# A change to a kernel

A Trainium2 kernel in raw Bass. Each change is traced through the code before it is run; then its result is given, and at the end why.

## The inputs

From the reference program:

~~~python
kernel_name = 'mk_conv_attn_hybrid_d2_conv_nchw256_r4_12e807'
~~~

The reference program's inputs, by name, type and shape:

~~~text
x: float32 [4, 64, 16, 16]
L0_conv_w1: float32 [16, 64]
L0_conv_gamma: float32 [16]
L0_conv_beta: float32 [16]
L0_conv_mean: float32 [16]
L0_conv_var: float32 [16]
L0_conv_w2: float32 [196, 16]
L0_conv_b2: float32 [196]
L0_conv_wp: float32 [64, 64]
L1_attn_Wq: float32 [64, 512]
L1_attn_Wk: float32 [64, 512]
L1_attn_Wv: float32 [64, 512]
L1_attn_Wo: float32 [512, 64]
L1_ffn_Wr: float32 [64, 8]
L1_ffn_br: float32 [8]
L1_ffn_W1: float32 [8, 64, 128]
L1_ffn_b1: float32 [8, 128]
L1_ffn_W2: float32 [8, 128, 64]
L1_ffn_b2: float32 [8, 64]
L1_ffn_gamma: float32 [64]
L1_ffn_beta: float32 [64]
~~~

## The kernel

This version passes the check below. Parts that the changes do not touch are left out, as marked.

~~~python
from contextlib import ExitStack
import concourse.bass as bass
from concourse import mybir
F32 = mybir.dt.float32
BF16 = mybir.dt.bfloat16
U32 = mybir.dt.uint32
ALU = mybir.AluOpType
ACT = mybir.ActivationFunctionType
AX = mybir.AxisListType
P = 128
B, C, H, W = 4, 64, 16, 16
HW = H * W
BH = B // 2
TOK = P
NS = HW // TOK
NT = BH * NS * 2
NQ = BH * NS
K = 7
PAD = K // 2
GC = 16
G = C // GC
CR = C // 4
QUAD = 32
GPAIR = QUAD // GC
HP = H // 2
WINR = K + 1
TAP0 = 2 * W - 1
TAPS = TAP0 + P + 1
EDGES = [*range(PAD), *range(W - PAD, W)]
YBLK = 4
WB = W // YBLK
YROWS = [(1, 1), (1, 2), (1, 3), None, (2, 1), (2, 2), (3, 1)]
PART1, PART2, PART3 = slice(0, 4 * CR), slice(4 * CR, 6 * CR), slice(6 * CR, 7 * CR)
BIAS0 = 7 * CR
GRP = C // 2
HEADS = 8
EXP = 8
FF = 128
TOPK = 2
CAPACITY = -(-B * HW * 5 // (4 * EXP))
EPS = 1e-5
BANK = 512
NBANK = 8
F_BN, F_MASK, F_W1, F_PICK = 0, 4, 6, 6 + 2 * CR
F_GROUP = F_PICK + 4 * CR
F_END = F_GROUP + P
C_ID, C_BLK, C_MEAN = 0, P, 2 * P
C_ROW = C_MEAN + 1
C_HALF = C_ROW + C
C_SIGN = C_HALF + B
C_OFFS = C_SIGN + B * TOPK
C_END = C_OFFS + B * TOPK
HH = HEADS // 2
VC = C + 1
WARM = {"start": 7, "stats": 2, "bands": 1, "norm1": 3, "gram": 1, "scores": 1,
        "deviations": 4, "softmax": 1, "values": 1, "m": 2, "output": 2, "norm2": 1,
        "logits": 2, "loads": 3, "scaled": 2, "two_best": 3, "choice": 2, "expert": 1, "sample": 2, "norm3": 5}
CHUNKS = [
    ("gn0", "V"), ("gn1", "V"), ("y", "A"), ("x0", "A"), ("x1", "A"), ("x2", "A"), ("ys0", "V"), ("ys1", "V"), ("ys2", "V"), ("ys3", "V"), ("x3", "A"),
    ("w0", "V"), ("w1", "V"), ("w2", "A"), ("w3", "A"), ("w4", "V"), ("w5", "A"), ("w6", "V"), ("w7", "A"),
    ("t0", "O"), ("t1", "O"), ("t2", "O"), ("t3", "O"), ("d0", "V"), ("d1", "V"), ("d2", "V"), ("d3", "V"),
    ("gram", "V"), ("eT", "A"), ("gq0", "V"), ("gq1", "A"), ("gm", "V"), ("attn0", "V"), ("attn1", "V"), ("rows", "A"), ("avar", "A"),
    ("o0", "O"), ("o1", "O"), ("v00", "V"), ("v01", "V"), ("v10", "V"), ("v11", "V"), ("m", "V"), ("o2", "O"), ("o3", "O"),
    ("t2T", "A"), ("fsum", "V"), ("fT", "A"), ("logits", "V"), ("loads", "V"),
    ("h0", "A"), ("h1", "A"), ("h2", "A"), ("h3", "A"), ("gates", "V"), ("h4", "A"), ("h5", "A"),
    ("h6", "A"), ("h7", "A"), ("ffn0", "V"), ("ffn1", "V"), ("ffn2", "V"), ("ffn3", "V"), ("nT0", "V"), ("nT1", "V"),
]
INDEX = {name: j for j, (name, _) in enumerate(CHUNKS)}
FIRST = [(t, k, l) for t in range(BH) for l in range(2) for k in range(TOPK)]
E_ACT = [("product", 0), ("product", 1), ("read", 0), ("root", 0), ("product", 2), ("read", 1), ("apply", 0), ("root", 1),
         ("product", 3), ("read", 2), ("apply", 1), ("root", 2), ("read", 3), ("apply", 2), ("root", 3), ("apply", 3)]
E_DVE = [("product", 0), ("product", 1), ("stats", 0), ("moments", 0), ("product", 2), ("invert", 0), ("shift", 0), ("stats", 1),
         ("apply", 0), ("moments", 1), ("product", 3), ("invert", 1), ("shift", 1), ("stats", 2), ("apply", 1), ("moments", 2),
         ("invert", 2), ("shift", 2), ("stats", 3), ("apply", 2), ("moments", 3), ("invert", 3), ("shift", 3), ("apply", 3)]
def reads_until(j):
    return sum(1 for _, r in CHUNKS[:j + 1] if r == CHUNKS[j][1])
def build(nc, d, out):
    with ExitStack() as ctx:
        def sb(name, shape, dt=F32):
            return ctx.enter_context(nc.sbuf_tensor(name, shape, dt))
        def sem(name):
            return ctx.enter_context(nc.semaphore(name))
# ... lines 83 to 93 left out
        sign_of = consts[0:B, C_SIGN:C_SIGN + B * TOPK]
        offs_of = consts[0:B, C_OFFS:C_OFFS + B * TOPK]
# ... lines 96 to 112 left out
        fw1 = sb("fw1", [P, EXP, FF])
        fw2 = sb("fw2", [P, EXP, C])
        fb1T = sb("fb1T", [P, EXP])
        fb2 = sb("fb2", [P, EXP, C])
# ... lines 117 to 124 left out
        taps = sb("taps", [P, G, 1 + len(EDGES), TAPS], BF16)
# ... lines 126 to 143 left out
        wqs = sb("wqs", [P, HEADS])
        wqm = sb("wqm", [P, HEADS])
        wqc = sb("wqc", [P, HEADS * C])
        wks = sb("wks", [P, HEADS, 2])
        wkm = sb("wkm", [P, HEADS, 2])
        prob = sb("prob", [P, HEADS, BH, C])
# ... lines 150 to 156 left out
        fsm = sb("fsm", [P, B])
        rt = sb("rt", [B, 3, EXP])
        rsc = sb("rsc", [B, EXP])
        rs = sb("rs", [B, 8])
        top = sb("top", [B, 8])
        topi = sb("topi", [B, 8], U32)
        pick = sb("pick", [B, TOPK], U32)
        etop = sb("etop", [B, TOPK])
        gdiag = sb("gdiag", [B, B * TOPK])
        gate = sb("gate", [P, B, TOPK])
        w1s = sb("w1s", [P, BH, TOPK, FF])
        w2s = sb("w2s", [P, B, TOPK, C])
        b2s = sb("b2s", [P, B, C])
        h = sb("h", [P, B, TOPK, HW])
        fb = sb("fb", [P, NT, C])
        u = sb("u", [P, NT, C])
        n = sb("n", [P, NT, C])
        res = sb("res", [P, BH, HW])
        norms = {k: (sb(k + "_st", [P, NT, 6]), sb(k + "_mv", [P, NT, 2]), sb(k + "_sd", [P, NT]), sb(k + "_nb", [P, NQ])) for k in "efn"}
        ps = ctx.enter_context(nc.psum_tensor("ps", [P, NBANK, BANK], F32))
        def bank(name):
            return ps[:, INDEX[name] % NBANK, :]
        written = sem("psum_written")
        read_v = sem("psum_read_by_vector")
        read_a = sem("psum_read_by_scalar")
        read_o = sem("psum_sums_read_by_scalar")
        v_seq = sem("vector_steps")
        dma = {k: sem("loaded_" + k) for k in ("const", "x", "xg", "front", "w2", "wp", "wq", "wk", "wv", "wo", "wr", "w_ffn", "fb1", "fb2", "gb", "br")}
        stored = sem("stored")
        const = {k: sem("made_" + k) for k in ("wk", "wks", "taps", "gram", "m", "xp", "ones", "eps", "zeros", "bias_rows")}
        made = {k: sem("done_" + k) for k in (
            "taps", "e", "wqs", "wks", "wqm", "wkm", "wqc", "wkc", "prob", "f", "gate", "w1s", "w2s", "b2s", "n", "bn_std", "e_g", "e_nb", "attn_in", "f_g", "n_g",
            "e_rs", "f_rs", "n_rs", "f_nb", "n_nb", "attn_out", "e_var", "e_std", "f_var", "f_std", "n_var", "n_std", "result",
            "tap_parts", "score_deviations_inverted", "row_sums_inverted", "residual_bias", "values_weighted", "group_variances", "group_deviations", "products_read_by_scalar",
            "gram_read_by_scalar", "scores_squared", "score_deviations", "m_read_by_scalar",
            "exp_first", "row_sum_inverted", "scaled_first_softmax", "two_best", "exp_second", "gate_difference", "gate_tanh",
            "gate_rows", "choice", "channel_moments",
            "bn_scale_shift", "reduction_parts", "w2_first", "w2_rest", "w2_second", "group_scales", "score_sums")}
        block = ctx.enter_context(nc.Block())
        def wait_chunk(eng, name):
            eng.wait_ge(written, INDEX[name] + 1)
        def wait_read(eng, name):
            j = INDEX[name]
            eng.wait_ge({"V": read_v, "A": read_a, "O": read_o}[CHUNKS[j][1]], reads_until(j))
        def involution_reads(eng, copy, names, read):
            for name in names:
                wait_chunk(eng, name)
                src = bank(name)
                i = int(name[1:])
                if name[0] == "x":
                    t_, q = divmod(4 * i, HP)
                    copy(xw[:, t_, q:q + 4, :], src).then_inc(read, 1)
                else:
                    g, w0 = i % G, 8 * (i // G)
                    copy(wt[:, :, :, :, :, g, w0:w0 + 8].rearrange("p l t q r w -> p (l t q) r w"),
                         src.rearrange("p (w r q) -> p q r w", w=8, r=2)).then_inc(read, 1)
        def read_product(eng, copy, i, quads, done):
            t_, s = divmod(i, NS)
            wait_chunk(eng, f"d{i}")
            for q in quads:
                r = slice(q * QUAD, (q + 1) * QUAD)
                g = q * GPAIR % G
                ins = copy(dsb[r, :, t_, 8 * s:8 * s + 8, :].rearrange("p g h w -> p h g w"),
                           bank(f"d{i}")[r, :].rearrange("p (h g w) -> p h g w", h=8, g=G)[:, :, g:g + GPAIR, :])
            ins.then_inc(done, 1)
        def choice(eng, b):
            return nc.values_load_multi_w_load_instructions(
                pick[b:b + 1, :], engines=[eng.engine], min_val=0, max_val=EXP - 1,
                skip_runtime_bounds_check_because="pick keeps the low three bits only, so it is below EXP")[1]
        def edge_taps(copy, v, done):
            w = EDGES[v - 1]
            lo, hi = max(0, PAD - w), min(K, W + PAD - w)
            at = TAP0 - PAD
            dst = taps[:, :, v, at:at + K * W].rearrange("p g (i j) -> p g i j", j=W)[:, :, :, lo:hi]
            copy(dst, w2c[:, :, :, lo:hi]).then_inc(done, 1)
        def high_half(ap):
            return ap.bitcast(BF16).rearrange("p (n two) -> p n two", two=2)[:, :, 1]
        @block.sync
        def _(sp):
            sp.dma_start(front[:, :], d["front"]).then_inc(dma["front"], 16)
            sp.dma_start(w2r[:, :], d["w2r"]).then_inc(dma["w2"], 16)
            sp.dma_start(x[:, :, :], d["x"].rearrange("(t u) c h w -> (u c) t (h w)", t=BH)).then_inc(dma["x"], 16)
            sp.dma_start(wpg[:, :, :, :], d["wpg"]).then_inc(dma["wp"], 16)
            for l in range(2):
                sp.dma_start(wq[l * C:(l + 1) * C, :], d["L1_attn_Wq"]).then_inc(dma["wq"], 16)
            sp.wait_ge(const["wk"], 1)
            for l in range(2):
                sp.dma_start(wk[l * C:(l + 1) * C, :, l, :], d["L1_attn_Wk"].rearrange("c (h e) -> c h e", h=HEADS)).then_inc(dma["wk"], 16)
            sp.dma_start(wvT[:, :, :], d["wvT"]).then_inc(dma["wv"], 16)
            sp.dma_start(fb1T[:, :], d["b1T"]).then_inc(dma["fb1"], 16)
            sp.dma_start(wo[:, :, :], d["wo"]).then_inc(dma["wo"], 16)
            for l in range(2):
                sp.dma_start(gb[l * C:(l + 1) * C, 0:1], d["L1_ffn_gamma"].rearrange("(c o) -> c o", o=1)).then_inc(dma["gb"], 16)
                sp.dma_start(gb[l * C:(l + 1) * C, 1:2], d["L1_ffn_beta"].rearrange("(c o) -> c o", o=1)).then_inc(dma["gb"], 16)
            for l in range(2):
                sp.dma_start(fw1[l * C:(l + 1) * C, :, :], d["L1_ffn_W1"].rearrange("e c f -> c e f")).then_inc(dma["w_ffn"], 16)
            sp.dma_start(fw2[:, :, :], d["L1_ffn_W2"].rearrange("e f j -> f e j")).then_inc(dma["w_ffn"], 16)
            for i in range(BH):
                sp.wait_ge(made["result"], i + 1)
# ... lines 256 to 258 left out
        def _(pool):
            def zero(ap, name):
                return pool.memset(ap, 0.0).then_inc(const[name], 1)
            zero(xp[:, :, 0:PAD, :], "xp")
            zero(xp[:, :, PAD + H:, :], "xp")
# ... lines 264 to 266 left out
            for l in range(2):
                pool.dma_start(wr[l * C:(l + 1) * C, :], d["L1_ffn_Wr"]).then_inc(dma["wr"], 16)
            pool.dma_start(br[:, :], d["L1_ffn_br"].rearrange("(o e) -> o e", o=1)).then_inc(dma["br"], 16)
            pool.dma_start(fb2[:, :, :], d["L1_ffn_b2"].rearrange("(o e) j -> o e j", o=1).broadcast_to([P, EXP, C])).then_inc(dma["fb2"], 16)
            pool.wait_ge(made["tap_parts"], 1)
            pool.wait_ge(const["taps"], 2)
            for v in (1, 2, 5):
                edge_taps(pool.tensor_copy, v, made["taps"])
            zero(gram[:, :, :], "gram")
            zero(m[:, :, :, :], "m")
            pool.wait_ge(made["wks"], 2)
            pool.tensor_scalar(wkm[:, :, :], wks[:, :, :], 1.0 / C, None, ALU.mult).then_inc(made["wkm"], 1)
            pool.wait_ge(made["wkm"], 1)
            for l in range(2):
                half = slice(l * C, (l + 1) * C)
                pool.tensor_tensor(wk[half, :, l, :], wk[half, :, l, :], wkm[half, :, l].unsqueeze(2).to_broadcast([C, HEADS, C]), ALU.subtract).then_inc(made["wkc"], 1)
            pool.wait_ge(made["wkc"], 2)
            pool.wait_ge(made["wqs"], 1)
            pool.tensor_scalar(wqm[:, :], wqs[:, :], 1.0 / C, None, ALU.mult).then_inc(made["wqm"], 1)
            pool.wait_ge(made["wqm"], 1)
            pool.tensor_tensor(wqc[:, :].rearrange("p (h d) -> p h d", h=HEADS), wq[:, :].rearrange("p (h d) -> p h d", h=HEADS),
                               wqm[:, :].unsqueeze(2).to_broadcast([P, HEADS, C]), ALU.subtract).then_inc(made["wqc"], 1)
            pool.wait_ge(made["f"], NQ)
            pool.wait_ge(made["f_g"], NQ)
            for i in range(BH):
                pool.wait_ge(made["b2s"], i + 1)
                pool.tensor_tensor(fb[:, 4 * i:4 * i + 4, :].rearrange("p (s l) c -> p s (l c)", s=NS), f[:, 4 * i:4 * i + 4, :].rearrange("p (s l) c -> p s (l c)", s=NS),
                                   b2s[:, 2 * i:2 * i + 2, :].rearrange("p l c -> p (l c)").unsqueeze(1).to_broadcast([P, NS, P]), ALU.add).then_inc(made["residual_bias"], 1)
        @block.scalar
        def _(act):
            act.dma_start(xg[:, :], d["x"].rearrange("b (g r) h w -> (b g) (r h w)", r=2)).then_inc(dma["xg"], 16)
            act.dma_start(consts[:, :], d["consts"]).then_inc(dma["const"], 16)
            act.preload_act_table(ACT.Sqrt)
            def copy(dst, src):
                return act.activation(dst, src, ACT.Copy)
            def root(k, i):
                _, mv, sd, _ = norms[k]
                act.wait_ge(made[k + "_var"], i + 1)
                act.activation(sd[:, 2 * i:2 * i + 2], mv[:, 2 * i:2 * i + 2, 1], ACT.Sqrt, bias=eps[:, :]).then_inc(made[k + "_std"], 1)
            def apply(k, dst, src, i):
                _, _, sd, nb = norms[k]
                j = 2 * i + 1
                act.wait_ge(made[k + "_nb"], i + 1)
                act.activation(dst[:, j, :], src[:, j, :], ACT.Identity, scale=sd[:, j:j + 1], bias=nb[:, i:i + 1]).then_inc(made[k + "_g"], 1)
            def read_input(i):
                act.wait_ge(made["attn_in"], i + 1)
                copy(t[:, 2 * i:2 * i + 2, :], bank(f"t{i}")[:, 0:P]).then_inc(read_o, 1)
            def read_output(i):
                act.wait_ge(made["attn_out"], i + 1)
                copy(t2[:, 2 * i:2 * i + 2, :], bank(f"o{i}")[:, 0:P]).then_inc(read_o, 1)
            act.wait_ge(const["eps"], 1)
            act.wait_ge(dma["front"], 16)
            act.activation(bn_t[:, 0:1], bnv[:, 3:4], ACT.Sqrt, bias=eps[:, :]).then_inc(made["bn_std"], 1)
            act.wait_ge(made["channel_moments"], 1)
            act.activation(gd[:, 0:1], gmv[:, 1:2], ACT.Sqrt, bias=eps[:, :]).then_inc(made["group_deviations"], 1)
            act.wait_ge(dma["w2"], 16)
            copy(w2a[:, :], w2r[:, :]).then_inc(made["w2_first"], 1)
# ... lines 324 to 327 left out
            act.activation(yf[:, :, :, :], bank("y").rearrange("p (o v) -> p o v", v=P)[:, 0, :].rearrange("p (q r w) -> p w r q", r=2, w=WB), ACT.Relu,
                           bias=bn_t[:, 5:6], scale=bn_t[:, 6:7]).then_inc(read_a, 1)
            act.wait_ge(made["tap_parts"], 1)
            act.wait_ge(const["taps"], 2)
            for v in (3, 4, 6):
                edge_taps(copy, v, made["taps"])
            involution_reads(act, copy, [c for c, r in CHUNKS[INDEX["x0"]:INDEX["w7"] + 1] if r == "A"], read_a)
            for step, i in E_ACT:
# ... lines 336 to 341 left out
                else:
                    apply("e", e, t, i)
            act.wait_ge(const["gram"], 1)
            wait_chunk(act, "gram")
            copy(gram[C:, :, C:], bank("gram")[C:, 0:BH * P].rearrange("p (t q) -> p t q", t=BH)[:, :, C:]).then_inc(made["gram_read_by_scalar"], 1)
            wait_chunk(act, "eT")
            copy(eT[:, :, :], bank("eT")).then_inc(read_a, 1)
            wait_chunk(act, "gq1")
            copy(gq[:, :, HH:, :], bank("gq1").rearrange("p (t h e) -> p t h e", t=BH, h=HH)).then_inc(read_a, 1)
            for i in range(2):
                wait_chunk(act, f"attn{i}")
                act.activation(asq[:, HH * i:HH * (i + 1), :, :], bank(f"attn{i}"), ACT.Square).then_inc(made["scores_squared"], 1)
            wait_chunk(act, "rows")
            act.activation(rsq[:, :, :, :], bank("rows")[0:C, 0:HEADS * BH * 2], ACT.Square).then_inc(read_a, 1)
            wait_chunk(act, "avar")
            act.activation(asd[:, :, :], bank("avar")[:, 0:HEADS * BH], ACT.Sqrt, bias=eps[:, :]).then_inc(read_a, 1)
            act.preload_act_table(ACT.Exp)
            for i in range(2):
                wait_read(act, f"attn{i}")
                act.activation(prob[:, HH * i:HH * (i + 1), :, :], ac[:, HH * i:HH * (i + 1), :, :], ACT.Exp).then_inc(made["prob"], 1)
            act.preload_act_table(ACT.Sqrt)
            act.wait_ge(const["m"], 1)
            wait_chunk(act, "m")
            copy(m[C:, :, 1, :], bank("m")[C:, 0:BH * C].rearrange("p (t j) -> p t j", t=BH)).then_inc(made["m_read_by_scalar"], 1)
# ... lines 366 to 376 left out
            act.wait_ge(dma["gb"], 64)
            wait_chunk(act, "t2T")
            act.activation(t2T[:, :, :], bank("t2T"), ACT.Identity, bias=gb[:, 1:2]).then_inc(read_a, 1)
            wait_read(act, "logits")
            act.activation(rt[:, 0, :], bank("logits")[0:B, 0:EXP], ACT.Exp, bias=rs[:, 0:1], accum_out=rs[:, 1:2]).then_inc(made["exp_first"], 1)
            wait_chunk(act, "fT")
            copy(fT[:, :, :], bank("fT")).then_inc(read_a, 1)
            act.wait_ge(made["scaled_first_softmax"], 1)
            act.activation(rt[:, 2, :], rt[:, 1, :], ACT.Exp, accum_out=rs[:, 3:4]).then_inc(made["exp_second"], 1)
            act.wait_ge(made["two_best"], 1)
            act.activation(etop[:, :], top[:, 0:TOPK], ACT.Exp).then_inc(made["exp_second"], 1)
            act.preload_act_table(ACT.Gelu)
            act.wait_ge(made["choice"], 1)
            chosen = [choice(act, b) for b in range(2)]
            act.wait_ge(made["gate_difference"], 1)
            act.activation(rs[:, 6:7], rs[:, 5:6], ACT.Tanh, scale=rs[:, 4:5]).then_inc(made["gate_tanh"], 1)
            act.wait_ge(dma["fb1"], 16)
            for i, (t_, k, l) in enumerate(FIRST):
                b = 2 * t_ + l
                if i == 4:
                    chosen += [choice(act, b) for b in range(2, B)]
                wait_chunk(act, f"h{i}")
                act.activation(h[:, b, k, :], bank(f"h{i}")[:, 0:HW], ACT.Gelu, bias=fb1T[:, bass.ds(chosen[b][k], 1)]).then_inc(read_a, 1)
            act.preload_act_table(ACT.Sqrt)
            root("n", 0)
            root("n", 1)
            apply("n", n, u, 0)
            root("n", 2)
            apply("n", n, u, 1)
            root("n", 3)
            apply("n", n, u, 2)
            apply("n", n, u, 3)
        @block.vector
        def _(dve):
            steps = [0]
            def mark(ins):
                steps[0] += 1
                ins.then_inc(v_seq, 1)
            def after_mark():
                dve.wait_ge(v_seq, steps[0])
            def link(ins):
                mark(ins)
                after_mark()
            def newton(cases):
                for r, _, tmp in cases:
                    ins = dve.tensor_tensor(tmp, r, r, ALU.mult)
                link(ins)
                for _, v, tmp in cases:
                    ins = dve.scalar_tensor_tensor(tmp, tmp, -0.5, v, ALU.mult, ALU.mult)
                link(ins)
                for r, _, tmp in cases:
                    ins = dve.scalar_tensor_tensor(r, tmp, 1.5, r, ALU.add, ALU.mult)
                link(ins)
            counted = {}
            def stats(k, src, i):
                for j in (2 * i, 2 * i + 1):
                    ins = dve.bn_stats(norms[k][0][:, j, :], src[:, j, :])
                mark(ins)
                counted[k, i] = steps[0]
            def moments(k, i):
                st, mv, _, _ = norms[k]
                dve.wait_ge(v_seq, counted[k, i])
                dve.bn_aggr(mv[:, 2 * i, :], st[:, 2 * i, :])
                dve.bn_aggr(mv[:, 2 * i + 1, :], st[:, 2 * i + 1, :]).then_inc(made[k + "_var"], 1)
            def invert(k, i):
                sd = norms[k][2][:, 2 * i:2 * i + 2]
                dve.wait_ge(made[k + "_std"], i + 1)
                dve.reciprocal(sd, sd).then_inc(made[k + "_rs"], 1)
            def shift(k, i):
                _, mv, sd, nb = norms[k]
                j = 2 * i + 1
                dve.wait_ge(made[k + "_var"], i + 1)
                dve.wait_ge(made[k + "_rs"], i + 1)
                dve.scalar_tensor_tensor(nb[:, i:i + 1], mv[:, j, 0:1], -1.0, sd[:, j:j + 1], ALU.mult, ALU.mult).then_inc(made[k + "_nb"], 1)
            def apply(k, dst, src, i, tiles=1):
                _, mv, sd, _ = norms[k]
                dve.wait_ge(made[k + "_var"], i + 1)
                dve.wait_ge(made[k + "_rs"], i + 1)
                for j in range(2 * i, 2 * i + tiles):
                    ins = dve.tensor_scalar(dst[:, j, :], src[:, j, :], mv[:, j, 0:1], sd[:, j:j + 1], ALU.subtract, ALU.mult)
                ins.then_inc(made[k], 1)
            def add_output(i):
                dve.wait_ge(made["residual_bias"], i // NS + 1)
                wait_chunk(dve, f"ffn{i}")
                dve.tensor_tensor(u[:, 2 * i:2 * i + 2, :].rearrange("p i c -> p (i c)"), bank(f"ffn{i}")[:, 0:P],
                                  fb[:, 2 * i:2 * i + 2, :].rearrange("p i c -> p (i c)"), ALU.add).then_inc(read_v, 1)
            dve.memset(eps[:, :], EPS).then_inc(const["eps"], 1)
            dve.memset(zeros[:, :], 0.0).then_inc(const["zeros"], 1)
            dve.memset(ones[:, :], 1.0).then_inc(const["ones"], 1)
            dve.memset(yc[7 * CR - CR:, :, :, :, :], 1.0).then_inc(const["bias_rows"], 1)
            dve.memset(taps[:, G // 2:, :, :], 0.0).then_inc(const["taps"], 1)
            dve.wait_ge(dma["xg"], 16)
            link(dve.bn_stats(gst[:, :], xg[:, :]))
            dve.bn_aggr(gmv[:, :], gst[:, :]).then_inc(made["channel_moments"], 1)
            dve.wait_ge(dma["front"], 16)
            mark(dve.tensor_scalar(bn_t[:, 1:2], bnv[:, 3:4], EPS, None, ALU.add))
            dve.wait_ge(made["bn_std"], 1)
            mark(dve.reciprocal(bn_t[:, 2:3], bn_t[:, 0:1]))
            dve.wait_ge(made["channel_moments"], 1)
            mark(dve.tensor_scalar(gd[:, 1:2], gmv[:, 1:2], EPS, None, ALU.add))
            dve.tensor_scalar(gs[:, 0:1], gmv[:, 0:1], -2.0, None, ALU.mult).then_inc(made["group_scales"], 1)
            dve.wait_ge(made["group_deviations"], 1)
            link(dve.reciprocal(gd[:, 2:3], gd[:, 0:1]))
# ... lines 480 to 501 left out
            dve.tensor_copy(taps[:, :, 0, at:at + K * W].rearrange("p g (i j) -> p g i j", j=W)[:, :, :, 0:K], w2c[:, :, :, :]).then_inc(made["taps"], 1)
# ... lines 503 to 516 left out
            dve.wait_ge(dma["wk"], 32)
            dve.reduce_sum(wqs[:, :], wq[:, :].rearrange("p (h e) -> p h e", h=HEADS), AX.X).then_inc(made["wqs"], 1)
            dve.wait_ge(const["wks"], 1)
            for l in range(2):
                r = slice(l * C, (l + 1) * C)
                dve.reduce_sum(wks[r, :, l], wk[r, :, l, :], AX.X).then_inc(made["wks"], 1)
            for step, i in E_DVE:
                if step == "product":
# ... lines 525 to 534 left out
                else:
                    apply("e", e, t, i)
            dve.wait_ge(const["gram"], 1)
            wait_chunk(dve, "gram")
            gr_ps = bank("gram")[:, 0:BH * P].rearrange("p (t q) -> p t q", t=BH)
# ... lines 540 to 547 left out
            wait_read(dve, "avar")
            dve.reciprocal(ar[:, :, :], asd[:, :, :]).then_inc(made["score_deviations_inverted"], 1)
            dve.wait_ge(made["score_deviations_inverted"], 1)
            for i in range(2):
                dve.tensor_tensor(ac[:, HH * i:HH * (i + 1), :, :], bank(f"attn{i}").rearrange("p (h t e) -> p h t e", h=HH, t=BH),
                                  ar[:, HH * i:HH * (i + 1), :].unsqueeze(3).to_broadcast([P, HH, BH, C]), ALU.mult).then_inc(read_v, 1)
            for i in range(2):
                wait_chunk(dve, f"v{i}1")
                two = INDEX[f"v{i}0"] % NBANK
                src = ps[:, two:two + 2, 0:HH * VC].rearrange("p l (k c) -> p l k c", c=VC)
                dve.reciprocal(rsum[:, i, :, :], src[:, :, :, C]).then_inc(made["row_sums_inverted"], 1)
                dve.wait_ge(made["row_sums_inverted"], i + 1)
                dve.tensor_tensor(pv[:, i, :, :, :, :].rearrange("p l k t c -> p l (k t) c"), src[:, :, :, 0:C],
                                  rsum[:, i, :, :].unsqueeze(3).to_broadcast([P, 2, HH, C]), ALU.mult).then_inc(read_v, 2)
            dve.wait_ge(const["m"], 1)
            wait_chunk(dve, "m")
            dve.tensor_copy(m[0:C, :, 0, :], bank("m")[0:C, 0:BH * C].rearrange("p (t j) -> p t j", t=BH)).then_inc(read_v, 1)
# ... lines 565 to 574 left out
            dve.tensor_tensor(fsm[:, :].rearrange("p (t l) -> p t l", l=2), bank("fsum")[:, 0:BH].unsqueeze(2).to_broadcast([P, BH, 2]),
                              half_of.rearrange("p (t l) -> p t l", l=2), ALU.mult).then_inc(read_v, 1)
            wait_chunk(dve, "logits")
            dve.tensor_reduce(rs[:, 0:1], bank("logits")[0:B, 0:EXP], AX.X, ALU.max, negate=True).then_inc(read_v, 1)
            dve.wait_ge(made["exp_first"], 1)
            dve.reciprocal(rs[:, 2:3], rs[:, 1:2]).then_inc(made["row_sum_inverted"], 1)
            wait_chunk(dve, "loads")
            dve.tensor_scalar(rsc[:, :], bank("loads")[0:B, 0:EXP], float(HW) / CAPACITY, 1.0, ALU.mult, ALU.max).then_inc(read_v, 1)
            wait_read(dve, "loads")
            link(dve.reciprocal(rsc[:, :], rsc[:, :]))
            dve.scalar_tensor_tensor(rt[:, 1, :], rt[:, 0, :], rs[:, 2:3], rsc[:, :], ALU.mult, ALU.mult).then_inc(made["scaled_first_softmax"], 1)
            dve.wait_ge(made["scaled_first_softmax"], 1)
            dve.max(top[:, :], rt[:, 1, :]).then_inc(made["two_best"], 1)
            dve.wait_ge(made["two_best"], 1)
            link(dve.max_index(topi[:, :], top[:, :], rt[:, 1, :]))
            dve.tensor_scalar(pick[:, :], topi[:, 0:TOPK], EXP - 1, None, ALU.bitwise_and).then_inc(made["choice"], 1)
            dve.wait_ge(made["choice"], 1)
            dve.wait_ge(dma["w_ffn"], 48)
            chosen = []
            for i, (t_, k, l) in enumerate(FIRST):
                r = slice(l * C, (l + 1) * C)
                if k == 0:
                    chosen.append(choice(dve, 2 * t_ + l))
                dve.tensor_copy(w1s[r, t_, k, :].unsqueeze(1), fw1[r, bass.ds(chosen[2 * t_ + l][k], 1), :]).then_inc(made["w1s"], 1)
                if i == 2:
                    dve.wait_ge(made["exp_second"], 2)
                    dve.reciprocal(rs[:, 4:5], rs[:, 3:4])
                    dve.tensor_scalar(rs[:, 5:6], etop[:, 0:1], etop[:, 1:2], 0.5, ALU.subtract, ALU.mult).then_inc(made["gate_difference"], 1)
                if i == 6:
                    dve.wait_ge(made["gate_tanh"], 1)
                    dve.wait_ge(dma["const"], 16)
                    dve.scalar_tensor_tensor(gdiag[:, :], sign_of, rs[:, 6:7], offs_of, ALU.mult, ALU.add).then_inc(made["gate_rows"], 1)
            wait_chunk(dve, "gates")
            dve.tensor_copy(gate[:, :, :].rearrange("p b k -> p (b k)"), bank("gates")[:, 0:B * TOPK]).then_inc(read_v, 1)
            wait_read(dve, "gates")
            dve.wait_ge(dma["fb2"], 16)
            for i in range(BH):
                bs = (2 * i, 2 * i + 1)
                for b in bs:
                    for k in range(TOPK):
                        dve.tensor_scalar(w2s[:, b, k, :].unsqueeze(1), fw2[:, bass.ds(chosen[b][k], 1), :], gate[:, b, k:k + 1], None, ALU.mult).then_inc(made["w2s"], 1)
                for b in bs:
                    ins = dve.tensor_scalar(b2s[:, b, :].unsqueeze(1), fb2[:, bass.ds(chosen[b][0], 1), :], gate[:, b, 0:1], None, ALU.mult)
                link(ins)
                for b in bs:
                    ins = dve.scalar_tensor_tensor(b2s[:, b, :].unsqueeze(1), fb2[:, bass.ds(chosen[b][1], 1), :], gate[:, b, 1:2], b2s[:, b, :].unsqueeze(1), ALU.mult, ALU.add)
                ins.then_inc(made["b2s"], 1)
            def result(i):
                wait_read(dve, "t2T")
                dve.wait_ge(dma["gb"], 64)
                wait_chunk(dve, f"nT{i}")
                dve.scalar_tensor_tensor(res[:, i, :], bank(f"nT{i}")[:, 0:HW], gb[:, 0:1], t2T[:, i, :], ALU.mult, ALU.add).then_inc(made["result"], 1)
            for step, i in (add_output, 0), (stats, 0), (add_output, 1), (moments, 0), (stats, 1), (add_output, 2), (moments, 1), (invert, 0), (stats, 2), \
                    (shift, 0), (invert, 1), (apply, 0), (add_output, 3), (moments, 2), (shift, 1), (stats, 3), (apply, 1), \
                    (invert, 2), (moments, 3), (shift, 2), (apply, 2), (invert, 3), (shift, 3), (apply, 3):
                if step is add_output:
                    add_output(i)
                elif step is stats:
                    wait_read(dve, f"ffn{i}")
# ... lines 634 to 641 left out
        def _(pe):
            def begin(name):
                j = INDEX[name]
                if j >= NBANK:
                    wait_read(pe, CHUNKS[j - NBANK][0])
                return bank(name)
            def mm(dst, lhsT, rhs, start=True, stop=True):
                return pe.matmul(dst, lhsT, rhs, start=start, stop=stop)
            def keep_warm(name, n):
                dst = begin(name)
                for _ in range(n):
                    mm(dst, zeros[:, 0:P], zeros[:, :])
            pe.wait_ge(const["zeros"], 1)
            keep_warm("gn0", WARM["start"])
            pe.wait_ge(dma["xg"], 16)
# ... lines 657 to 672 left out
            def windows(i):
                dst = begin(f"x{i}")
                for j in range(4):
                    t_, q = divmod(4 * i + j, HP)
                    ins = pe.transpose(dst[:, j * P:(j + 1) * P], xp[:, t_, 2 * q:2 * q + WINR, :], ident)
                ins.then_inc(written, 1)
            def spread(src, rows, done=False):
                for j in range(YBLK):
                    blk_ = slice(2 * CR * j, 2 * CR * (j + 1))
                    for l in range(2):
                        ins = mm(bank(f"ys{j}")[rows, 0:HW].rearrange("p (v o l q) -> p v o l q", v=WB, o=2, l=2)[:, :, :, l, :],
                                 ypick[blk_, l, 0:rows.stop - rows.start], high_half(src[blk_, :]).rearrange("p (v o q) -> p v o q", v=WB, o=2))
                    if done:
                        ins.then_inc(written, 1)
            y_parts = [yf[:, :, :, :].rearrange("p w r q -> p (w r q)"), *(yr[:, k, :, :, :].rearrange("p w r q -> p (w r q)") for k in range(2))]
            pe.wait_ge(const["xp"], 2)
            pe.wait_ge(dma["const"], 16)
            windows(0)
            wait_read(pe, "y")
# ... lines 692 to 719 left out
            def group_product(i):
                t_, s = divmod(i, NS)
                dst = begin(f"d{i}")
                for j in range(4):
                    q = 4 * s + j
                    for l in range(2):
                        ins = mm(dst[l * C:(l + 1) * C, j * P:(j + 1) * P], xw[:, t_, q, l * C:(l + 1) * C], wt[:, l, t_, q, :, :, :])
                ins.then_inc(written, 1)
            def project(i):
                t_, s = divmod(i, NS)
                wait_read(pe, f"d{i}")
                pe.wait_ge(made["products_read_by_scalar"], i + 1)
                for g in range(GPAIR):
                    ins = mm(bank(f"t{i}")[:, 0:P], dsb[:, g, t_, 8 * s:8 * s + 8, :], wpg[:, g, :, :], False, g == GPAIR - 1)
                ins.then_inc(made["attn_in"], 1)
# ... lines 735 to 799 left out
            for i in range(2):
                pe.wait_ge(made["prob"], i + 1)
                dsts = [begin(f"v{i}{l}") for l in range(2)]
                for q in range(HH):
# ... lines 804 to 839 left out
            for i in range(NQ):
                t_, s = divmod(i, NS)
                pe.wait_ge(made["f"], i + 1)
                pe.wait_ge(made["f_g"], i + 1)
                ins = mm(fsum_[:, t_:t_ + 1], f[:, 2 * i:2 * i + 2, :], meanw, s == 0, s == NS - 1)
                if i == NQ - 1:
# ... lines 846 to 851 left out
            dst = begin("logits")[0:B, 0:EXP]
            pe.wait_ge(const["ones"], 1)
            pe.wait_ge(dma["br"], 16)
            mm(dst, ones[0:1, 0:B], br[:, :], True, False)
# ... lines 856 to 860 left out
            pe.wait_ge(made["row_sum_inverted"], 1)
            wait_read(pe, "logits")
            mm(dst, rs[:, 2:3].to_broadcast([B, B]), rt[:, 0, :]).then_inc(written, 1)
            keep_warm("h0", WARM["loads"])
            pe.wait_ge(made["scaled_first_softmax"], 1)
            keep_warm("h0", WARM["scaled"])
            pe.wait_ge(made["two_best"], 1)
            keep_warm("h0", WARM["two_best"])
            pe.wait_ge(made["choice"], 1)
            keep_warm("h0", WARM["choice"])
            wait_read(pe, "fT")
            for i, (t_, k, l) in enumerate(FIRST):
                r = slice(l * C, (l + 1) * C)
                if i == 4:
                    dst = begin("gates")[:, 0:B * TOPK]
                    pe.wait_ge(made["gate_rows"], 1)
                    mm(dst, ones[0:B, :], gdiag[:, :]).then_inc(written, 1)
                if i:
                    keep_warm(f"h{i}", WARM["expert" if k else "sample"])
                pe.wait_ge(made["w1s"], i + 1)
                mm(begin(f"h{i}")[:, 0:HW], w1s[r, t_, k, :], fT[r, t_, :]).then_inc(written, 1)
            for i in range(NQ):
                t_, s = divmod(i, NS)
                dst = begin(f"ffn{i}")
                wait_read(pe, f"h{4 * t_ + 3}")
                pe.wait_ge(made["w2s"], 4 * (t_ + 1))
                for l in range(2):
                    b = 2 * t_ + l
                    for k in range(TOPK):
                        ins = mm(dst[:, l * C:(l + 1) * C], h[:, b, k, s * TOK:(s + 1) * TOK], w2s[:, b, k, :], k == 0, k == TOPK - 1)
                ins.then_inc(written, 1)
            keep_warm("nT0", WARM["norm3"])
            for i in range(BH):
                dst = begin(f"nT{i}")
                for s in range(NS):
                    j = NS * i + s
                    pe.wait_ge(made["n"], j + 1)
                    pe.wait_ge(made["n_g"], j + 1)
                    ins = pe.transpose(dst[:, s * P:(s + 1) * P], n[:, 2 * j:2 * j + 2, :], ident)
                ins.then_inc(written, 1)
NAMES = ["x", "L1_attn_Wq", "L1_attn_Wk", "L1_ffn_Wr", "L1_ffn_br", "L1_ffn_W1",
         "L1_ffn_W2", "L1_ffn_b2", "L1_ffn_gamma", "L1_ffn_beta"]
def shape_constants(np):
    c = np.zeros((P, C_END), np.float32)
    p = np.arange(P)
    c[:, C_ID:C_ID + P] = np.eye(P)
    c[:, C_BLK:C_BLK + P] = (p[:, None] // C == p[None, :] // C) / (C * C)
    c[:, C_MEAN] = 1.0 / HW
    c[:, C_HALF:C_HALF + B] = p[:, None] // C == np.arange(B)[None, :] % 2
    for b in range(B):
        c[b, C_SIGN + TOPK * b:C_SIGN + TOPK * (b + 1)] = [0.5, -0.5]
        c[b, C_OFFS + TOPK * b:C_OFFS + TOPK * (b + 1)] = 0.5
    c[0:C, C_ROW:C_ROW + C] = 1.0 / C
    return c
def front_layout(np, w1, gamma, beta, mean, var, w2, b2, wp):
    f = np.zeros((P, F_END), np.float32)
    for i, v in enumerate((gamma, beta, mean, var)):
        f[:, F_BN + i] = np.tile(v, 2 * YBLK)
# ... lines 919 to 942 left out
def kernel(**inputs):
# ... lines 944 to 956 left out
    dram = {k[3:]: nc.dram_tensor(k, v.shape, F32, kind="ExternalInput").ap() for k, v in arrays.items()}
    out = nc.dram_tensor("out", (B, C, H, W), F32, kind="ExternalOutput").ap()
# ... lines 959 to 962 left out
~~~

## The check

Each version is built for the chip and then run in the instruction-level simulator with its race detector on. The run must end, and the outputs must be finite and agree with the reference within bounds. A version can fail by a data race, a semaphore race, a deadlock, NaN or inf, wrong values, a read of memory that it has not written, or a refusal by the build. The simulator fills memory that was never written with NaN and refuses most reads of bytes that still belong to an earlier tile.

## Change 1, to the kernel above

~~~diff
--- before.py
+++ after.py
@@ -54,7 +54,7 @@
 VC = C + 1
 WARM = {"start": 7, "stats": 2, "bands": 1, "norm1": 3, "gram": 1, "scores": 1,
         "deviations": 4, "softmax": 1, "values": 1, "m": 2, "output": 2, "norm2": 1,
-        "logits": 2, "loads": 3, "scaled": 2, "two_best": 3, "choice": 2, "expert": 1, "sample": 2, "norm3": 5}
+        "logits": 2, "loads": 3, "scaled": 2, "two_best": 2, "choice": 4, "norm3": 5}
 CHUNKS = [
     ("gn0", "V"), ("gn1", "V"), ("y", "A"), ("x0", "A"), ("x1", "A"), ("x2", "A"), ("ys0", "V"), ("ys1", "V"), ("ys2", "V"), ("ys3", "V"), ("x3", "A"),
     ("w0", "V"), ("w1", "V"), ("w2", "A"), ("w3", "A"), ("w4", "V"), ("w5", "A"), ("w6", "V"), ("w7", "A"),
@@ -62,11 +62,11 @@
     ("gram", "V"), ("eT", "A"), ("gq0", "V"), ("gq1", "A"), ("gm", "V"), ("attn0", "V"), ("attn1", "V"), ("rows", "A"), ("avar", "A"),
     ("o0", "O"), ("o1", "O"), ("v00", "V"), ("v01", "V"), ("v10", "V"), ("v11", "V"), ("m", "V"), ("o2", "O"), ("o3", "O"),
     ("t2T", "A"), ("fsum", "V"), ("fT", "A"), ("logits", "V"), ("loads", "V"),
-    ("h0", "A"), ("h1", "A"), ("h2", "A"), ("h3", "A"), ("gates", "V"), ("h4", "A"), ("h5", "A"),
+    ("h0", "A"), ("h1", "A"), ("gates", "V"), ("h2", "A"), ("h3", "A"), ("h4", "A"), ("h5", "A"),
     ("h6", "A"), ("h7", "A"), ("ffn0", "V"), ("ffn1", "V"), ("ffn2", "V"), ("ffn3", "V"), ("nT0", "V"), ("nT1", "V"),
 ]
 INDEX = {name: j for j, (name, _) in enumerate(CHUNKS)}
-FIRST = [(t, k, l) for t in range(BH) for l in range(2) for k in range(TOPK)]
+FIRST = [(t, k, l) for t in range(BH) for k in range(TOPK) for l in range(2)]
 E_ACT = [("product", 0), ("product", 1), ("read", 0), ("root", 0), ("product", 2), ("read", 1), ("apply", 0), ("root", 1),
          ("product", 3), ("read", 2), ("apply", 1), ("root", 2), ("read", 3), ("apply", 2), ("root", 3), ("apply", 3)]
 E_DVE = [("product", 0), ("product", 1), ("stats", 0), ("moments", 0), ("product", 2), ("invert", 0), ("shift", 0), ("stats", 1),
@@ -166,7 +166,10 @@
         gate = sb("gate", [P, B, TOPK])
         w1s = sb("w1s", [P, BH, TOPK, FF])
         w2s = sb("w2s", [P, B, TOPK, C])
+        b1s = sb("b1s", [P, B, TOPK])
         b2s = sb("b2s", [P, B, C])
+        b2t = sb("b2t", [P, TOPK, C])
+        w2c_g = sb("w2c_g", [P, 2, TOPK, C])
         h = sb("h", [P, B, TOPK, HW])
         fb = sb("fb", [P, NT, C])
         u = sb("u", [P, NT, C])
@@ -185,7 +188,7 @@
         stored = sem("stored")
         const = {k: sem("made_" + k) for k in ("wk", "wks", "taps", "gram", "m", "xp", "ones", "eps", "zeros", "bias_rows")}
         made = {k: sem("done_" + k) for k in (
-            "taps", "e", "wqs", "wks", "wqm", "wkm", "wqc", "wkc", "prob", "f", "gate", "w1s", "w2s", "b2s", "n", "bn_std", "e_g", "e_nb", "attn_in", "f_g", "n_g",
+            "taps", "e", "wqs", "wks", "wqm", "wkm", "wqc", "wkc", "prob", "f", "gate", "w1s", "w1s_g", "w2s", "w2s_g", "b1s", "b1s_g", "b2s", "b2s_g", "bias_parts", "w2c_g", "n", "bn_std", "e_g", "e_nb", "attn_in", "f_g", "n_g",
             "e_rs", "f_rs", "n_rs", "f_nb", "n_nb", "attn_out", "e_var", "e_std", "f_var", "f_std", "n_var", "n_std", "result",
             "tap_parts", "score_deviations_inverted", "row_sums_inverted", "residual_bias", "values_weighted", "group_variances", "group_deviations", "products_read_by_scalar",
             "gram_read_by_scalar", "scores_squared", "score_deviations", "m_read_by_scalar",
@@ -223,6 +226,20 @@
             return nc.values_load_multi_w_load_instructions(
                 pick[b:b + 1, :], engines=[eng.engine], min_val=0, max_val=EXP - 1,
                 skip_runtime_bounds_check_because="pick keeps the low three bits only, so it is below EXP")[1]
+        def first_layer(eng, b, copied, bias):
+            t_, l = divmod(b, 2)
+            r = slice(l * C, (l + 1) * C)
+            mine = choice(eng, b)
+            for k in range(TOPK):
+                eng.tensor_copy(w1s[r, t_, k, :].unsqueeze(1), fw1[r, bass.ds(mine[k], 1), :]).then_inc(copied, 1)
+            if l:
+                eng.wait_ge(copied, TOPK * (t_ + 1))
+            for k in range(TOPK):
+                eng.tensor_copy(b1s[:, b, k:k + 1], fb1T[:, bass.ds(mine[k], 1)]).then_inc(bias, 1)
+            return mine
+        def second_layer(eng, b, mine, scaled):
+            for k in range(TOPK):
+                eng.tensor_scalar(w2s[:, b, k, :].unsqueeze(1), fw2[:, bass.ds(mine[k], 1), :], gate[:, b, k:k + 1], None, ALU.mult).then_inc(scaled, 1)
         def edge_taps(copy, v, done):
             w = EDGES[v - 1]
             lo, hi = max(0, PAD - w), min(K, W + PAD - w)
@@ -286,9 +303,32 @@
             pool.wait_ge(made["wqm"], 1)
             pool.tensor_tensor(wqc[:, :].rearrange("p (h d) -> p h d", h=HEADS), wq[:, :].rearrange("p (h d) -> p h d", h=HEADS),
                                wqm[:, :].unsqueeze(2).to_broadcast([P, HEADS, C]), ALU.subtract).then_inc(made["wqc"], 1)
+            pool.wait_ge(dma["w_ffn"], 48)
+            pool.wait_ge(dma["fb1"], 16)
+            pool.wait_ge(made["choice"], 1)
+            chosen = {}
+            for i, b in enumerate((1, 3)):
+                chosen[b] = first_layer(pool, b, made["w1s_g"], made["b1s_g"])
+                pool.wait_ge(made["b1s_g"], TOPK * (i + 1))
+            for i, b in enumerate((1, 3)):
+                for k in range(TOPK):
+                    pool.tensor_copy(w2c_g[:, i, k, :].unsqueeze(1), fw2[:, bass.ds(chosen[b][k], 1), :]).then_inc(made["w2c_g"], 1)
+            wait_read(pool, "gates")
+            pool.wait_ge(made["w2c_g"], 2 * TOPK)
+            for i, b in enumerate((1, 3)):
+                pool.tensor_tensor(w2s[:, b, :, :], w2c_g[:, i, :, :], gate[:, b, :].unsqueeze(2).to_broadcast([P, TOPK, C]), ALU.mult).then_inc(made["w2s_g"], 1)
+            pool.wait_ge(dma["fb2"], 16)
             pool.wait_ge(made["f"], NQ)
             pool.wait_ge(made["f_g"], NQ)
             for i in range(BH):
+                b = 2 * i + 1
+                for k in range(TOPK):
+                    pool.tensor_copy(b2t[:, k, :].unsqueeze(1), fb2[:, bass.ds(chosen[b][k], 1), :]).then_inc(made["bias_parts"], 1)
+                pool.wait_ge(made["bias_parts"], (TOPK + 1) * i + TOPK)
+                pool.tensor_tensor(b2t[:, :, :], b2t[:, :, :], gate[:, b, :].unsqueeze(2).to_broadcast([P, TOPK, C]), ALU.mult).then_inc(made["bias_parts"], 1)
+                pool.wait_ge(made["bias_parts"], (TOPK + 1) * (i + 1))
+                pool.tensor_tensor(b2s[:, b, :], b2t[:, 0, :], b2t[:, 1, :], ALU.add).then_inc(made["b2s_g"], 1)
+                pool.wait_ge(made["b2s_g"], i + 1)
                 pool.wait_ge(made["b2s"], i + 1)
                 pool.tensor_tensor(fb[:, 4 * i:4 * i + 4, :].rearrange("p (s l) c -> p s (l c)", s=NS), f[:, 4 * i:4 * i + 4, :].rearrange("p (s l) c -> p s (l c)", s=NS),
                                    b2s[:, 2 * i:2 * i + 2, :].rearrange("p l c -> p (l c)").unsqueeze(1).to_broadcast([P, NS, P]), ALU.add).then_inc(made["residual_bias"], 1)
@@ -386,17 +426,13 @@
             act.wait_ge(made["two_best"], 1)
             act.activation(etop[:, :], top[:, 0:TOPK], ACT.Exp).then_inc(made["exp_second"], 1)
             act.preload_act_table(ACT.Gelu)
-            act.wait_ge(made["choice"], 1)
-            chosen = [choice(act, b) for b in range(2)]
             act.wait_ge(made["gate_difference"], 1)
             act.activation(rs[:, 6:7], rs[:, 5:6], ACT.Tanh, scale=rs[:, 4:5]).then_inc(made["gate_tanh"], 1)
-            act.wait_ge(dma["fb1"], 16)
             for i, (t_, k, l) in enumerate(FIRST):
                 b = 2 * t_ + l
-                if i == 4:
-                    chosen += [choice(act, b) for b in range(2, B)]
+                act.wait_ge(made["b1s_g" if l else "b1s"], TOPK * t_ + k + 1)
                 wait_chunk(act, f"h{i}")
-                act.activation(h[:, b, k, :], bank(f"h{i}")[:, 0:HW], ACT.Gelu, bias=fb1T[:, bass.ds(chosen[b][k], 1)]).then_inc(read_a, 1)
+                act.activation(h[:, b, k, :], bank(f"h{i}")[:, 0:HW], ACT.Gelu, bias=b1s[:, b, k:k + 1]).then_inc(read_a, 1)
             act.preload_act_table(ACT.Sqrt)
             root("n", 0)
             root("n", 1)
@@ -590,35 +626,24 @@
             dve.tensor_scalar(pick[:, :], topi[:, 0:TOPK], EXP - 1, None, ALU.bitwise_and).then_inc(made["choice"], 1)
             dve.wait_ge(made["choice"], 1)
             dve.wait_ge(dma["w_ffn"], 48)
-            chosen = []
-            for i, (t_, k, l) in enumerate(FIRST):
-                r = slice(l * C, (l + 1) * C)
-                if k == 0:
-                    chosen.append(choice(dve, 2 * t_ + l))
-                dve.tensor_copy(w1s[r, t_, k, :].unsqueeze(1), fw1[r, bass.ds(chosen[2 * t_ + l][k], 1), :]).then_inc(made["w1s"], 1)
-                if i == 2:
-                    dve.wait_ge(made["exp_second"], 2)
-                    dve.reciprocal(rs[:, 4:5], rs[:, 3:4])
-                    dve.tensor_scalar(rs[:, 5:6], etop[:, 0:1], etop[:, 1:2], 0.5, ALU.subtract, ALU.mult).then_inc(made["gate_difference"], 1)
-                if i == 6:
-                    dve.wait_ge(made["gate_tanh"], 1)
-                    dve.wait_ge(dma["const"], 16)
-                    dve.scalar_tensor_tensor(gdiag[:, :], sign_of, rs[:, 6:7], offs_of, ALU.mult, ALU.add).then_inc(made["gate_rows"], 1)
+            dve.wait_ge(dma["fb1"], 16)
+            chosen = {0: first_layer(dve, 0, made["w1s"], made["b1s"])}
+            dve.wait_ge(made["exp_second"], 2)
+            dve.reciprocal(rs[:, 4:5], rs[:, 3:4])
+            dve.tensor_scalar(rs[:, 5:6], etop[:, 0:1], etop[:, 1:2], 0.5, ALU.subtract, ALU.mult).then_inc(made["gate_difference"], 1)
+            chosen[2] = first_layer(dve, 2, made["w1s"], made["b1s"])
+            dve.wait_ge(made["gate_tanh"], 1)
+            dve.wait_ge(dma["const"], 16)
+            dve.scalar_tensor_tensor(gdiag[:, :], sign_of, rs[:, 6:7], offs_of, ALU.mult, ALU.add).then_inc(made["gate_rows"], 1)
             wait_chunk(dve, "gates")
             dve.tensor_copy(gate[:, :, :].rearrange("p b k -> p (b k)"), bank("gates")[:, 0:B * TOPK]).then_inc(read_v, 1)
             wait_read(dve, "gates")
+            for b in (0, 2):
+                second_layer(dve, b, chosen[b], made["w2s"])
             dve.wait_ge(dma["fb2"], 16)
-            for i in range(BH):
-                bs = (2 * i, 2 * i + 1)
-                for b in bs:
-                    for k in range(TOPK):
-                        dve.tensor_scalar(w2s[:, b, k, :].unsqueeze(1), fw2[:, bass.ds(chosen[b][k], 1), :], gate[:, b, k:k + 1], None, ALU.mult).then_inc(made["w2s"], 1)
-                for b in bs:
-                    ins = dve.tensor_scalar(b2s[:, b, :].unsqueeze(1), fb2[:, bass.ds(chosen[b][0], 1), :], gate[:, b, 0:1], None, ALU.mult)
-                link(ins)
-                for b in bs:
-                    ins = dve.scalar_tensor_tensor(b2s[:, b, :].unsqueeze(1), fb2[:, bass.ds(chosen[b][1], 1), :], gate[:, b, 1:2], b2s[:, b, :].unsqueeze(1), ALU.mult, ALU.add)
-                ins.then_inc(made["b2s"], 1)
+            for b in (0, 2):
+                link(dve.tensor_scalar(b2s[:, b, :].unsqueeze(1), fb2[:, bass.ds(chosen[b][0], 1), :], gate[:, b, 0:1], None, ALU.mult))
+                dve.scalar_tensor_tensor(b2s[:, b, :].unsqueeze(1), fb2[:, bass.ds(chosen[b][1], 1), :], gate[:, b, 1:2], b2s[:, b, :].unsqueeze(1), ALU.mult, ALU.add).then_inc(made["b2s"], 1)
             def result(i):
                 wait_read(dve, "t2T")
                 dve.wait_ge(dma["gb"], 64)
@@ -871,19 +896,18 @@
             wait_read(pe, "fT")
             for i, (t_, k, l) in enumerate(FIRST):
                 r = slice(l * C, (l + 1) * C)
-                if i == 4:
+                if i == 2:
                     dst = begin("gates")[:, 0:B * TOPK]
                     pe.wait_ge(made["gate_rows"], 1)
                     mm(dst, ones[0:B, :], gdiag[:, :]).then_inc(written, 1)
-                if i:
-                    keep_warm(f"h{i}", WARM["expert" if k else "sample"])
-                pe.wait_ge(made["w1s"], i + 1)
+                pe.wait_ge(made["w1s_g" if l else "w1s"], TOPK * t_ + k + 1)
                 mm(begin(f"h{i}")[:, 0:HW], w1s[r, t_, k, :], fT[r, t_, :]).then_inc(written, 1)
             for i in range(NQ):
                 t_, s = divmod(i, NS)
                 dst = begin(f"ffn{i}")
                 wait_read(pe, f"h{4 * t_ + 3}")
-                pe.wait_ge(made["w2s"], 4 * (t_ + 1))
+                pe.wait_ge(made["w2s"], TOPK * (t_ + 1))
+                pe.wait_ge(made["w2s_g"], t_ + 1)
                 for l in range(2):
                     b = 2 * t_ + l
                     for k in range(TOPK):
~~~

### Trace

**Step 1. The diff, hunk by hunk.**
- `WARM`: "two_best" becomes 2, "choice" becomes 4, and "expert" and "sample" go.
- `CHUNKS`: "gates" moves ahead of h2. `FIRST` becomes t, k, l order.
- SBUF: `b1s`, `b2t` and `w2c_g` are added.
- Semaphores: w1s_g, w2s_g, b1s, b1s_g, b2s_g, bias_parts and w2c_g are added.
- Helpers `first_layer` and `second_layer` are added.
- Pool: builds w1s, b1s, w2s and b2s for samples 1 and 3.
- Scalar: drops its register loads and takes its bias from `b1s`.
- Vector: handles samples 0 and 2 only.
- PE: gates at i == 2, new waits, no keep_warm between the h matmuls.

**Step 2. Chunk numbers.** Rows of `CHUNKS` before h0 hold 11+8+8+9+9+5 = 50 entries, so h0=50, h1=51, gates=52, h2=53, h3=54, h4=55, h5=56, h6=57, h7=58, ffn0..3=59..62, nT0=63, nT1=64. PE increments `written` in the order h0, h1, gates, h2, since `if i == 2` precedes the i=2 matmul. `wait_chunk` values 51, 52, 53, 54 therefore match. Vector reads loads, gates, ffn0 in V order and Scalar reads fT, h0..h7 in A order, so `reads_until` stays true.

**Step 3. Does any moved chunk land on a bank still in use?** gates takes bank 4 after o3 (44), and `begin` waits on read_o for `read_output`. h2 takes bank 5 after t2T (A). h3 takes bank 6 after fsum (V). h4 takes bank 7 after fT (A). h5 takes bank 0 after logits (48, V). logits also has a Scalar reader, the first Exp, which does not count on read_v. PE has already passed `pe.wait_ge(made["row_sum_inverted"], 1)`, and Vector gives that after `made["exp_first"]`, so the Scalar read is over. h6 follows loads, h7 follows h0, ffn0 follows h1, ffn1 (bank 4) follows gates with V, ffn2 and ffn3 follow h2 and h3, nT0 and nT1 follow h4 and h5. Every predecessor has the role its wait uses.

**Step 4. The order of FIRST.** i=0..3 gives (0,0,0), (0,0,1), (0,1,0), (0,1,1); i=7 gives (1,1,1). Both PE and Scalar unpack it by name. `wait_read(pe, f"h{4 * t_ + 3}")` covers h3, the last of t=0, and h7, the last of t=1. All four h slices a ffn matmul reads are covered.

**Step 5. w1s counts.** Vector runs samples 0 then 2: w1s reaches 1, 2, 3, 4. PE waits `TOPK * t_ + k + 1`: 1 at i=0, 2 at i=2, 3 at i=4, 4 at i=6. Pool runs samples 1 then 3 and w1s_g goes the same way for i=1, 3, 5, 7. Could Pool's second copy complete before its first? The Trainium skill's GPSIMD reference says each core starts N+1 after its own share of N, and completion needs all eight cores, so the second cannot complete first. Each semaphore has one incrementing engine. The halves 0:64 and 64:128 are disjoint.

**Step 6. b1s.** Writes are `b1s[:, b, k:k+1]` from `fb1T[:, bass.ds(mine[k], 1)]`, both [128,1]. Vector and Pool each wait `dma["fb1"]` at 16 first. Scalar waits b1s or b1s_g at 1..4, matching sample and k, and reads the same column as bias. Scalar's own removed waits on fb1 and choice guarded only accesses that went with them. The inner Pool wait `copied >= TOPK*(t_+1)` is 2 for b=1 and 4 for b=3, each met by copies already issued.

**Step 7. Registers on Pool.** `pick` is read after `pool.wait_ge(made["choice"], 1)`. Four values are held, fewer than the eight that Vector held before.

**Step 8. w2s on Pool.** Four copies into `w2c_g` bring its semaphore to 4, and `2 * TOPK` = 4 is waited before any read. The same skill warns that successive Pool instructions are no barrier between cores, though here each core reads its own partitions. `gate` comes from Vector's copy with `read_v`, awaited by `wait_read(pool, "gates")`. Shapes are [128,2,64] on all three operands. PE needs w2s_g at 1, then 2: one increment each for samples 1 and 3. Vector's w2s reaches 2, then 4, against waits of 2 and 4. The Pool operands are all SBUF.

**Step 9. b2t reuse.** For i=0 the copies give 1, 2; the wait is 2; the multiply in place gives 3; the wait is 3; the add gives b2s_g=1, awaited. For i=1 the copies overwrite b2t after the add has completed, giving 4, 5; the wait is 3+2=5; the multiply gives 6; the wait is 6; the add gives b2s_g=2. The fb sum then reads b2s columns 2i and 2i+1: the first by `made["b2s"]` at i+1 (now one increment per sample 0, 2), the second by b2s_g at i+1. fb2 is waited at 16 before use.

**Step 10. Vector neighbours.** The first b2s product is followed by `link`, so the next instruction reads settled bytes. `second_layer` reads gate after `wait_read(dve, "gates")`. The rs[4] reciprocal and rs[5] difference do not depend on each other; Scalar's Tanh reads both on gate_difference, attached to the later instruction of a strict FIFO engine, and that pair is carried over unaltered. gdiag waits gate_tanh and const.

**Step 11. Is there a cycle?** PE at i=2 waits gate_rows; Vector gives it after gate_tanh; Scalar runs Tanh before waiting for h0, and needs only gate_difference, which Vector gives after sample 0. PE h1 needs w1s_g, which Pool gives after choice, before it waits for gates. Pool's gates wait needs PE past h1 only. Vector's add_output waits residual_bias, after all of its b2s work. Pool's waits on f and f_g concern earlier results, which logits already depended on. No loop closes.

**Step 12. Warm-up and resources.** keep_warm on h0 writes bank 2 behind the m reads, with more or fewer repeats only; the h0 matmul starts afresh. The printed uses of "expert" and "sample" are gone. Semaphores: 5+16+1+10+63 = 95, plus 7 is 102, against the 256 on the core, of which some are reserved. SBUF grows 32+512+1024 bytes a partition; the full total cannot be formed because allocations are left out.

**Step 13. Weighing.** No fault was found. The riskiest new access is Pool's repeated use of `b2t`, with in-place multiply and cross-sample overwrite; `pool.wait_ge(made["b2s_g"], i + 1)` and the two bias_parts waits close it. The next riskiest is the shifted PSUM rotation, closed by `begin`. The remaining doubt lies in left-out lines and the builder's view of register-addressed Pool operands. The forecast is a pass.

Verdict before the run: it passes the check (chance of passing: 88 in 100).

### Result

The version passed the check. It also gave the right result on a Trainium2 chip.

## Why change 1 passed

A near version failed with a data race:

~~~text
RaceCondition: Serialization hazard (Pool instruction with Q7 core 0 reading SBUF partitions 64-79 then Pool instruction with Q7 core 4 reading SBUF partitions 64-79): the earlier instruction is Pool instruction #26 and engine Pool is only synchronized with Pool instructions through #24 when the current instruction issues; two Q7 cores both reading, or both writing, the same 16 SBUF partitions at the same time can corrupt data and hang the Pool engine (seen on trn2 hardware). Make the Pool engine wait for the earlier instruction's completion before it issues the current one.
Earlier instruction:
[cut]
~~~

From that version to this one:

~~~diff
--- before.py
+++ after.py
@@ -233,4 +233,6 @@
             for k in range(TOPK):
                 eng.tensor_copy(w1s[r, t_, k, :].unsqueeze(1), fw1[r, bass.ds(mine[k], 1), :]).then_inc(copied, 1)
+            if l:
+                eng.wait_ge(copied, TOPK * (t_ + 1))
             for k in range(TOPK):
                 eng.tensor_copy(b1s[:, b, k:k + 1], fb1T[:, bass.ds(mine[k], 1)]).then_inc(bias, 1)
@@ -307,8 +309,9 @@
             chosen = {}
             for i, b in enumerate((1, 3)):
-                mine = first_layer(pool, b, made["w1s_g"], made["b1s_g"])
+                chosen[b] = first_layer(pool, b, made["w1s_g"], made["b1s_g"])
+                pool.wait_ge(made["b1s_g"], TOPK * (i + 1))
+            for i, b in enumerate((1, 3)):
                 for k in range(TOPK):
-                    pool.tensor_copy(w2c_g[:, i, k, :].unsqueeze(1), fw2[:, bass.ds(mine[k], 1), :]).then_inc(made["w2c_g"], 1)
-                chosen[b] = mine
+                    pool.tensor_copy(w2c_g[:, i, k, :].unsqueeze(1), fw2[:, bass.ds(chosen[b][k], 1), :]).then_inc(made["w2c_g"], 1)
             wait_read(pool, "gates")
             pool.wait_ge(made["w2c_g"], 2 * TOPK)
~~~

The easiest place to break was `first_layer` on Pool. For samples 1 and 3, `r` starts at partition 64, so the `w1s` copy gives partitions 64-79 to Q7 core 0. The `b1s` copy starts at partition 0, so core 4 takes the same partitions.

The message supplies the deciding rule: two cores reading, or both writing, the same 16 partitions at once can corrupt data and hang Pool. The GPSIMD page adds that successive Pool instructions are no barrier between cores.

`if l: eng.wait_ge(copied, TOPK * (t_ + 1))` makes Pool wait for 2, then 4, before the `b1s` copies. The near version lacked it. Its message names core 0, then core 4, on 64-79, with Pool synchronized only through #24. That is likely the second `w1s` copy of sample 1 against the first `b1s` copy.

The reverse change of start, from sample 1's `b1s` copies to sample 3's `w1s` copies, is closed by `pool.wait_ge(made["b1s_g"], TOPK * (i + 1))`. Moving the `w2c_g` copies to a second loop keeps start-0 copies from preceding sample 3's start-64 copies unwaited. A version with only one of these protections is not run.

The trace in hindsight. The forecast was right, but the main risk was never named. Steps 5 and 6 came nearest: step 6 counted the `copied` wait as 2 and 4, yet never asked what it protects, and step 5 looked only at completion order.

Step 11 is false in "Pool's gates wait needs PE past h1 only": the gates matmul also waits `made["gate_rows"]`, hence Vector past `gate_tanh`. No cycle follows.

Step 13 is false in "The riskiest new access is Pool's repeated use of `b2t`": those instructions all start at partition 0, and each one that depends on an earlier one waits for it. The near failure lay in `first_layer`.

The pass settles step 13's doubt about register-addressed Pool operands. Step 12 left the SBUF total open because allocations are left out; the build accepted it.

To carry over. When work moves to Pool, list the start partition of each instruction's operands, and where the start changes between two reads, or between two writes, over shared partitions, require a wait or an explicit drain that covers the earlier instruction's completion, even between two reads.
